# A change to a kernel

A Trainium2 kernel in raw Bass. Each change is traced through the code before it is run; then its result is given, and at the end why.

## The inputs

From the reference program:

~~~python
kernel_name = 'mk_gnn_preln_d4_gnn_r8_3bf275'
~~~

The reference program's inputs, by name, type and shape:

~~~text
x: float32 [6250, 64]
src: int32 [200000]
dst: int32 [200000]
edge_type_8: int32 [200000]
edge_weight: float32 [200000]
L0_gnn_w1: float32 [64, 64]
L0_gnn_b1: float32 [64]
L0_gnn_w2: float32 [64, 64]
L0_gnn_b2: float32 [64]
L1_gnn_W1: float32 [128, 64]
L1_gnn_b1: float32 [64]
L1_gnn_W2: float32 [64, 64]
L1_gnn_b2: float32 [64]
L2_gnn_W_self: float32 [64, 64]
L2_gnn_b_self: float32 [64]
L2_gnn_W_neigh: float32 [64, 64]
L2_gnn_b_neigh: float32 [64]
L3_gnn_basis1: float32 [4, 64, 64]
L3_gnn_comp1: float32 [8, 4]
L3_gnn_root1: float32 [64, 64]
L3_gnn_bias1: float32 [64]
L3_gnn_basis2: float32 [4, 64, 64]
L3_gnn_comp2: float32 [8, 4]
L3_gnn_root2: float32 [64, 64]
L3_gnn_bias2: float32 [64]
~~~

## The kernel

This version passes the check below. Parts that the changes do not touch are left out, as marked.

~~~python
import concourse.bass as bass
from concourse import mybir
from contextlib import ExitStack
N = 6250
E = 200000
D = 64
T = 8
NB = 4
P = 128
J = 50
NPAD = P * J
ST = 2
GH = 2
G = ST * GH
SH = P * GH
SC = ST * SH
K = 8
KD = 4
NI = -(-E // (SC * K))
NS = NI * K
EP = NS * SC
EH = EP // ST
NCH = NS * G
AW = D + T
JG = 10
NG = J // JG
# ... lines 27 to 31 left out
ROUND = 1.5 * 2.0 ** 23
# ... lines 33 to 37 left out
NGRP = -(-(NC + NPAD // WN) // P)
TP = NGRP * P
BS = P // WN
NF = 4
CW = (J + T) * WN
# ... lines 43 to 48 stand in the diff
               gcn_w1, gcn_b1, gcn_w2, gcn_b2,
               edge_w1, edge_b1, edge_w2, edge_b2,
               self_wT, self_b, neigh_wT, neigh_b,
               basis1, comp1, root1, bias1, basis2, comp2, root2, bias2, out):
    f32, f16, bf16, i32 = mybir.dt.float32, mybir.dt.float16, mybir.dt.bfloat16, mybir.dt.int32
    ALU = mybir.AluOpType
    ACT = mybir.ActivationFunctionType
    AX = mybir.AxisListType
    tab = nc.dram_tensor("node_table", [NPAD, D], f32).ap()
    ytab = nc.dram_tensor("typed_table", [NPAD * T, D], f32).ap()
    spread = nc.dram_tensor("spread_table", [EP + NPAD, AW], f32).ap()
    scans = nc.dram_tensor("scan_rows", [EP, D], f32).ap()
    flags_d = nc.dram_tensor("keep_and_type_rows", [2, EP], bf16).ap()
# ... lines 62 to 67 stand in the diff
            return ctx.enter_context(nc.sbuf_tensor(name, shape, dt))
        def sem(name):
            return ctx.enter_context(nc.semaphore(name))
        src_i = sb("src_i", [P, NCH + K * G], i32)
        srct_i = sb("srct_i", [P, NCH + K * G], i32)
        wgt_inv = sb("wgt_inv", [P, 2 * NCH])
        wgt_s, inv_s = wgt_inv[:, 0:NCH], wgt_inv[:, NCH:2 * NCH]
# ... lines 75 to 82 left out
        ax = big[:, 2 * J * D:].rearrange("p (j d) -> p j d", d=AW)
        cnt = sb("cnt", [P, J, T])
# ... lines 85 to 110 left out
        picked = sb("picked_nodes", [P, D, JB])
        ident = sb("ident", [P, P])
        lower = sb("lower", [P, P])
        iota_hi = sb("iota_hi", [P, P, HQ], f16)
        iota_r = sb("iota_r", [P, CW, HQ], f16)
        ones16 = sb("ones16", [P, 1], bf16)
# ... lines 117 to 123 stand in the diff
        eb2 = sb("eb2", [P, 1])
        wz = [sb(f"wz{n}", [P, 2, T * D]) for n in range(2)]
        tsl = sb("tsl", [P, 2, JG * D])
        zrow = 16 * AW
        zero = tsl[:, :, :].rearrange("p b n -> p (b n)")[:, 0:zrow]
        bas = [sb(f"bas{n}", [P, NB, D]) for n in range(2)]
        com = [sb(f"com{n}", [P, T, NB]) for n in range(2)]
# ... lines 131 to 138 stand in the diff
        group_t = scn[:, :, :].rearrange("p b n -> p (b n)")[0:NS // 4, 0:2 * P].bitcast(f16)
        row_h = sb("row_half", [P, J])
        row_u = sb("row_edge", [P, J])
        row_q = sb("row_pair", [P, J])
        row_k = sb("row_superchunk", [P, J])
# ... lines 144 to 150 stand in the diff
        fst_k = sb("first_steps", [CP, CK])
        fst_g = sb("first_groups", [CP, HB])
# ... lines 153 to 162 left out
        slr = sb("slot_rows", [P, 2, AW])
        slt = sb("slot_scans", [AW, 2, P])
        chk = gat[:, 0:2, :, :, :].rearrange("p k g t d -> p (k g t d)")
        cst = gat[:, :, :, :, :].rearrange("p (b x) g t d -> p b (x g t d)", b=2)
        srw = dmp[:, 0:2, :, :, :].rearrange("p k t g d -> p k (t g d)")[:, :, 0:AW]
        cuts = [KD * G * AW] + [2 * G * D] * 2 + [2 * SH] * 5
# ... lines 169 to 176 stand in the diff
        wprod = shared[:, 0:T * NB * D].rearrange("p (t b o) -> p t b o", t=T, b=NB)
        row_t = shared[:, 0:NCH]
        keep_r = shared[:, NCH:NCH + NCH // 2].bitcast(bf16)
        typ_r = shared[:, 2 * NCH:2 * NCH + NCH // 2].bitcast(bf16)
        acc = [a.bitcast(bf16).rearrange("p (j n) -> p j n", j=J + T)
               for a in (shared[:, 0:aw], big[:, x3w:x3w + aw])]
        ps = ctx.enter_context(nc.psum_tensor("ps", [P, 8 * 512], f32))
        def bank(n, w=512):
            return ps[:, 512 * n:512 * n + w]
# ... lines 186 to 191 left out
        s_const = sem("constants_made")
# ... lines 193 to 254 left out
        s_scan = sem("superchunks_scanned")
        s_back = sem("scans_transposed_back")
        s_evac = sem("scan_rows_evacuated")
        s_dump = [sem(f"scan_rows_dumped{h}") for h in range(KD // 2)]
        s_keep = [sem(f"keep_loaded{h}") for h in range(KD // 2)]
        s_axe = [sem(f"spread_rows_loaded{h}") for h in range(KD // 2)]
        s_axc = sem("spread_rows_split")
        s_cross = sem("crossing_rows_masked")
        s_crs = sem("crossing_rows_summed")
        s_mid = sem("middle_row_loaded")
        s_fil = sem("target_rows_filled")
        s_hsum = sem("edge_hidden_summed")
        s_tpr = sem("type_products_made")
# ... lines 268 to 273 stand in the diff
        s_lt = sem("node_groups_transposed")
        s_lc = sem("node_transposes_copied")
# ... lines 276 to 289 left out
        MLP = 1
# ... lines 291 to 295 left out
        def nth(q):
            return q - 1
# ... lines 298 to 317 left out
        PLAIN = [key for key in ORDER_M if key[0] not in ("y0", "y1")]
        def product_slot(key):
            return 3 if key[0] in ("ng", "r1", "r2") else 2 + PLAIN.index(key) % 2
        def slot_read(key):
            before = [n for n, other in enumerate(PLAIN[:PLAIN.index(key)]) if product_slot(other) == product_slot(key)]
# ... lines 323 to 330 left out
        def since(eng, semaphore, value):
            if not isinstance(value, int) or value > 0:
                eng.wait_ge(semaphore, value)
# ... lines 334 to 345 left out
        def eights(eng, body, lag=0, tail=0):
# ... lines 347 to 353 left out
            for c in range(NI - tail, NI):
                for n in range(K):
                    unit(c, n, lambda m: True)
            for n in range(lag):
                unit(NI, n, lambda m, n=n: m > n)
# ... lines 359 to 365 stand in the diff
            for g in range(2):
                unit(g)
# ... lines 368 to 372 left out
        def is_at(s, unit):
            return isinstance(s, int) and s == unit
# ... lines 375 to 383 left out
        def place(s, c, n, ahead):
            c1, n1 = c + (n + ahead) // K, (n + ahead) % K
# ... lines 386 to 400 left out
        def _(sp):
            sp.dma_start(src_i[:, 0:NCH], src).then_inc(s_edge, 16)
            sp.dma_start(fst[:, :].bitcast(i32).unsqueeze(2),
                         dst_row.rearrange("a (b e) -> (a b e)", e=32).rearrange("(p c e) -> p c e", c=CK, e=CH)[:, :, 0:1],
                         allow_slow_non_contiguous=True).then_inc(s_fst, 16)
            sp.dma_start(xs[:, :, :], x.rearrange("(p j) d -> p j d", j=J)).then_inc(s_x, 16)
            sp.dma_start(row_d.bitcast(i32), dst_row).then_inc(s_row, 16)
            sp.dma_start(row_p.bitcast(i32), prev_row).then_inc(s_row, 16)
# ... lines 409 to 414 stand in the diff
            for n, row in enumerate((keep_r, typ_r)):
                sp.dma_start(flags_d[n, :].rearrange("(p m) -> p m", p=P), row).then_inc(s_rowd, 16)
            sp.wait_ge(s_kpd, 16)
            sp.dma_start(keep0[0:AW, :], keep_d.rearrange("g u -> (g u)")[None, :].to_broadcast([AW, TP])).then_inc(s_kpl, 16)
            sp.wait_ge(s_zs, 1)
            for n, (w, b) in {"g1": (gcn_w1, gcn_b1), "g2": (gcn_w2, gcn_b2),
# ... lines 421 to 425 left out
                if b is not None:
                    sp.dma_start(bias[n][:, :], b[None, :].to_broadcast([P, D])).then_inc(s_w, 16)
            for h in range(ST):
                sp.dma_start(eb2[D * h:D * h + D, :], edge_b2[:, None]).then_inc(s_w, 16)
            for n, (ba, co) in enumerate(((basis1, comp1), (basis2, comp2))):
                for h in range(2):
                    sp.dma_start(bas[n][D * h:D * h + D, :, :], ba.rearrange("b i o -> i b o")).then_inc(s_w, 16)
                sp.dma_start(com[n][:, :, :], co[None, :, :].to_broadcast([P, T, NB])).then_inc(s_w, 16)
            sp.wait_ge(s_chk, 16)
            for z in range(zero_parts):
                r = min(zero_per, zero_rows - z * zero_per)
                sp.dma_start(spread[z * zero_per:z * zero_per + r, :].rearrange("(p r) d -> p (r d)", p=P),
                             zero[:, 0:r // P * AW]).then_inc(s_zero, 16)
# ... lines 439 to 441 left out
            sp.dma_start(ax, sums_d[0:NPAD, :].rearrange("(p j) d -> p j d", j=J)).then_inc(s_ax, 16)
            sp.dma_start(wgt_s, wgt).then_inc(s_wgt, 16)
            def table(q, rows):
                for g in range(NG):
                    c = slice(g * JG, g * JG + JG)
                    sp.wait_ge(s_tabrdy, (q - 1) * NG + g + 1)
                    sp.dma_start(tab.rearrange("(p j) d -> p j d", j=J)[:, c, :], rows[:, c, :]).then_inc(s_tab, 16)
            def typed_table(m):
                rows = ytab.rearrange("(p j t) d -> p j (t d)", j=J, t=T)
                for y in range(J // 5):
# ... lines 452 to 466 stand in the diff
                             ).then_inc(s_axe[h], 16)
            def load_groups(c, h):
                rows = group_d[bass.ds(c * K + h * KD, KD), :].rearrange("k e -> (k e)")[None, :].to_broadcast([P, KD * P])
                sp.dma_start(grows[:, KD * h:KD * h + KD, :].rearrange("p k e -> p (k e)"), rows).then_inc(s_grl[h], 16)
            def edge_pass(q):
                if BY_PRODUCT[q]:
                    sp.wait_ge(s_grd, 16)
                    since(sp, s_msk, products_until(q, 0, 0))
                    for h in range(2):
                        load_groups(0, h)
# ... lines 477 to 499 stand in the diff
                eights(sp, step, 0, 1)
                for h in range(2):
                    sp.wait_ge(s_dump[h], 32 * NI * q)
                sp.dma_start(mid[:, :], scans[MIDROW:MIDROW + 1, :].to_broadcast([P, D])).then_inc(s_mid, 16)
# ... lines 504 to 515 left out
            for h in range(KD // 2):
                sp.wait_ge(s_keep[h], flags_loaded(NPASS, h, 0))
            sp.wait_ge(s_out, 16 * NG)
        @block.gpsimd
        def _(pool):
            loose = {"allow_small_or_imprecise_dtypes": True}
# ... lines 522 to 531 left out
            nc.gpsimd.memset(ones[:, :], 1.0).then_inc(s_iota, 1)
            nc.gpsimd.memset(ident[:, :], 0.0)
            nc.gpsimd.memset(lower[:, :], 0.0).then_inc(s_const, 1)
            pool.wait_ge(s_const, 1)
            nc.gpsimd.affine_select(out=ident[:, :], in_=ident[:, :], compare_op=ALU.not_equal, fill=1.0,
                                    base=0, pattern=[[-1, P]], channel_multiplier=1)
            nc.gpsimd.affine_select(out=lower[:, :], in_=lower[:, :], compare_op=ALU.is_ge, fill=1.0,
                                    base=0, pattern=[[-1, P]], channel_multiplier=1).then_inc(s_const, 1)
            nc.gpsimd.memset(zero, 0.0)
            for b in bd.values():
                nc.gpsimd.memset(b[:, :], 0.0)
            for w in wz:
                nc.gpsimd.memset(w[:, :, :], 0.0)
# ... lines 545 to 554 stand in the diff
                ins.then_inc(s_cen, 1)
                pool.wait_ge(s_cen, passed[0])
            def sums(rows, result):
                w = D // 2
                while w:
                    to = ws[:, :, 0:w] if w > 1 else result.unsqueeze(2)
                    follow(nc.gpsimd.tensor_tensor(to, rows[:, :, 0:w], rows[:, :, w:2 * w], ALU.add))
                    rows, w = ws, w // 2
# ... lines 563 to 570 left out
            def gather_chunks(x):
                nc.gpsimd.indirect_dma_start(chk[:, :], None, ctab[:, :],
                                             bass.IndirectOffsetOnAxis(ap=chunk_i[:, x:x + 1], axis=0)).then_inc(s_chk, 16)
# ... lines 574 to 578 left out
            for b in range(2):
                pool.wait_ge(s_ctd[b], 16 * 2 * ST)
# ... lines 581 to 589 left out
            def edge_pass(q):
# ... lines 591 to 596 left out
                def step(s, c, k, live):
                    pool.wait_ge(s_idx, nth(q) * IDXF + s + 1)
# ... lines 599 to 609 left out
                for h in range(KD // 2):
                    pool.wait_ge(s_dump[h], 32 * NI * q)
                if q == MLP:
                    pool.wait_ge(s_endi, 1)
                for j in range(J):
                    nc.gpsimd.indirect_dma_start(es[:, j, :], None, scans[:, :],
                                                 bass.IndirectOffsetOnAxis(ap=end_i[:, j:j + 1], axis=0)
                                                 ).then_inc(s_ends[j // JG], 16)
            pool.wait_ge(s_zero, 16 * zero_parts)
            for j in range(J):
                if j % JG == 0:
# ... lines 621 to 626 stand in the diff
        def _(act):
            roots = [0]
# ... lines 629 to 632 left out
            def keep_transposed(name, g):
# ... lines 634 to 636 left out
                nc.scalar.copy(tsl[:, c % 2, :], wide(c % 2)).then_inc(s_lc, 1)
            def typed(m, g, some=range(JG)):
                for j in range(g * JG + some[0], g * JG + some[-1] + 1):
# ... lines 640 to 642 left out
                    nc.scalar.copy(ysl[:, y % 2, j % 5, :], bank(4 + j % 2)).then_inc(s_ya, 1)
            def group(g):
                return slice(g * JG, g * JG + JG)
            def edge_pass(q):
                lag = 3 if q == MLP else 1
                def step(s, c, n, live):
                    b, k = n % 2, n % KD
# ... lines 650 to 666 stand in the diff
                    if live(lag):
                        c1, n1 = lagged(c, n, lag)
                        k1 = n1 % KD
                        act.wait_ge(s_back, nth(q) * NS + s - lag + 1)
                        since(act, s_dump[k1 // 2], 16 * (nth(q) * NI * 2 + c1 * 2 + n1 // KD))
                        nc.scalar.copy(dmp[:, k1, :, :, :],
                                       bank(2 + k1 % 2, G * D).rearrange("p (g t d) -> p t g d", g=GH, t=ST)
                                       ).then_inc(s_evac, 1)
                        if k1 % 2:
                            act.wait_ge(s_evac, nth(q) * NS + s - lag + 1)
# ... lines 677 to 681 left out
            for n in range(4 * ST):
# ... lines 683 to 689 left out
                act.wait_ge(s_cte, GH * n + GH)
                rows = ctab[(n // 4 * NS + n % 4 * (NS // 4)) * 2:(n // 4 * NS + (n % 4 + 1) * (NS // 4)) * 2, :]
                act.dma_start(rows.rearrange("(s u) n -> s (u n)", u=2), cst[0:NS // 4, n % 2, :]).then_inc(s_ctd[n % 2], 16)
            act.wait_ge(s_grt, 1)
            nc.scalar.copy(group_t, bank(1)[0:NS // 4, :]).then_inc(s_grk, 1)
# ... lines 695 to 704 left out
            def keep_slot_rows(b, h, live):
# ... lines 706 to 708 left out
                nc.scalar.copy(srw[:, h, :], bank(7, AW)).then_inc(s_srw, 1)
# ... lines 710 to 734 left out
            for t in range(NG + 1):
                if t < NG:
                    act.wait_ge(s_le, PLAIN.index(("g1", t)) + 1)
# ... lines 738 to 774 left out
        def _(dve):
            v = nc.vector
            chained, roots = [0], [0]
            def link(ins):
                chained[0] += 1
                ins.then_inc(s_v, 1)
                dve.wait_ge(s_v, chained[0])
# ... lines 782 to 789 left out
            def rows(a, n=J):
# ... lines 791 to 804 left out
            def product(name, g, write):
                key = (name, g)
                dve.wait_ge(s_lm, ORDER_M.index(key) + 1)
# ... lines 808 to 910 left out
            def mask_sources(g):
                dve.wait_ge(s_chk, 16 * (g + 1))
                since(dve, s_kt, g)
                v.scalar_tensor_tensor(out=klm[:, :], in0=chk[:, 0:CH], scalar=sc_w[:, bass.ds(g, 1)], in1=chk[:, CH:2 * CH],
                                       op0=ALU.is_equal, op1=ALU.mult).then_inc(s_klm, 1)
# ... lines 916 to 923 left out
            dve.wait_ge(s_ctt, GH * 4 * ST)
            for n in range(3):
                last = v.tensor_copy(x3[:, :, n * D:n * D + D], ws[:, :, :])
                if n < 2:
                    link(last)
                    link(v.tensor_tensor(ws[:, :, :], ws[:, :, :], x3[:, :, n * D:n * D + D], ALU.subtract))
            last.then_inc(s_x3, 1)
# ... lines 931 to 940 stand in the diff
                for n in range(2):
                    for b in range(NB):
                        last = v.tensor_tensor(wprod[:, :, b, :], bas[n][:, b, :].unsqueeze(1).to_broadcast([P, T, D]),
                                               com[n][:, :, b:b + 1].to_broadcast([P, T, D]), ALU.mult)
                    link(last)
                    for h in range(2):
                        half = slice(D * h, D * h + D)
                        last = v.tensor_reduce(out=wz[n][half, h, :].rearrange("p (t o) -> p t o", t=T),
                                               in_=wprod[half, :, :, :].rearrange("p t b o -> p t o b"),
                                               axis=AX.X, op=ALU.add)
                    link(last)
            def sum_terms(b, h, live):
# ... lines 953 to 957 left out
                v.tensor_copy(slr[:, h, D:AW], bank(4 + h)[:, 3 * D:3 * D + T]).then_inc(s_sum, 1)
# ... lines 959 to 993 left out
            def split_rows(rows, c):
                def by_group(a):
                    return a[:, c, :].rearrange("p (a b) d -> p a d b", b=JB)
                for n in range(3):
                    last = v.tensor_copy(x3p[:, n, c.start // JB:c.stop // JB, :, :], by_group(rows))
                    if n < 2:
# ... lines 1000 to 1002 left out
                        rows = hs
                return last
            def mask_groups(q, s, c, n):
# ... lines 1006 to 1010 left out
                v.tensor_tensor(masks[:, n % 2, :, :], grows[:, n, :].unsqueeze(1).to_broadcast([P, JA, P]),
                                grp_id[:, :, :], ALU.is_equal).then_inc(s_msk, 1)
            def pick_nodes(q, s, c, n):
# ... lines 1014 to 1017 left out
                since(dve, s_pick, products_until(q, c, n))
                v.scalar_tensor_tensor(out=picked[:, :, :], in0=node_id[:, :].unsqueeze(1).to_broadcast([P, D, JB]),
                                       scalar=nodes[:, bass.ds(s, 1)],
                                       in1=product_bank(q, n).rearrange("p (d b) -> p d b", b=JB),
                                       op0=ALU.is_equal, op1=ALU.mult).then_inc(s_chosen, 1)
# ... lines 1023 to 1028 stand in the diff
                    if q != MLP:
                        since(dve, s_tab, 16 * NG * 2)
                        split_rows(hs, slice(0, J)).then_inc(s_x3p, 1)
                    for s in range(3):
                        mask_groups(q, s, 0, s)
                        if s == 0:
                            pick_nodes(q, 0, 0, 0)
# ... lines 1036 to 1043 stand in the diff
                        dve.wait_ge(s_gat[n], gathered(q, s, c, n))
                        v.tensor_copy(idx[:, n, :], idx_tab[q][:, bass.ds((s + K) * G, G)]).then_inc(s_idx, 1)
                        if n in BY_PRODUCT[q] and scale is not None:
                            dve.wait_ge(s_pick, products_until(q, c, n + 1))
                        if scale is not None:
                            rows4 = gat[:, n, :, :, :].rearrange("p g t d -> p (g t) d")
                            v.tensor_tensor(rows4, rows4,
                                            scale[:, bass.ds(s * G, G)].unsqueeze(2).to_broadcast([P, G, D]),
                                            ALU.mult).then_inc(s_scl, 1)
                    if q == MLP and live(0):
                        s1, c1, n1, there = place(s, c, n, 1)
# ... lines 1055 to 1082 stand in the diff
                                             scn[:, b, SH - 1:SH], ALU.mult, op).then_inc(s_scan, 1)
                    if live(0):
                        for ahead, work in ((1, pick_nodes), (3, mask_groups)):
                            s1, c1, n1, there = place(s, c, n, ahead)
                            if there and not (q == MLP and ahead == 1):
# ... lines 1088 to 1134 left out
            def scaled_sums(c):
                v.tensor_tensor(ws[:, c, :], ax[:, c, 0:D], cols(gcnf[:, c], JG), ALU.mult).then_inc(s_lin, 1)
# ... lines 1137 to 1141 left out
            v.tensor_tensor_scan(csum[:, :], ones[:, :], deg[:, :], 0.0, ALU.mult, ALU.add).then_inc(s_tot, 1)
# ... lines 1143 to 1147 left out
            for t in range(NG + 1):
# ... lines 1149 to 1160 left out
                if t > 0:
                    product("ea", t - 1, lambda c, o: v.tensor_tensor(ax[:, c, 0:D], o, rows(bias["ea"], JG), ALU.add))
                    dve.wait_ge(s_le, PLAIN.index(("ea", t - 1)) + 1)
                    dve.sem_inc(s_sprd, 1)
                    product("eb", t - 1, lambda c, o: v.tensor_copy(ws[:, c, :], o))
                    dve.wait_ge(s_le, PLAIN.index(("eb", t - 1)) + 1)
                    dve.sem_inc(s_tabrdy, 1)
                if t < NG:
                    product("g2", t, lambda c, o: v.tensor_tensor(xs[:, c, :], o, xs[:, c, :], ALU.add))
                    dve.wait_ge(s_le, PLAIN.index(("g2", t)) + 1)
                    centre(group(t))
            split_rows(ws, group(NG - 1)).then_inc(s_x3p, 1)
            for g in range(NG):
# ... lines 1174 to 1184 stand in the diff
                    norm(group(t - 1)).then_inc(s_tabrdy, 1)
                if t < NG:
# ... lines 1187 to 1200 left out
            for t in range(NG + 1):
                if t > 0:
                    norm(group(t - 1)).then_inc(s_lin, 1)
                if t < NG:
# ... lines 1205 to 1208 left out
                    dve.wait_ge(s_le, PLAIN.index(("ng", t)) + 1)
                    centre(c)
            fill_index(3)
            dve.wait_ge(s_lin, BY_VECTOR.index(("r1", 0)))
# ... lines 1213 to 1222 left out
            dve.wait_ge(s_lin, BY_VECTOR.index(("r2", 0)))
# ... lines 1224 to 1233 left out
        def _(pe):
            pe.wait_ge(s_const, 2)
# ... lines 1236 to 1245 left out
            nc.tensor.transpose(bank(2)[0:NGRP, 2 * P:3 * P], mk[:, :], ident[:, :]).then_inc(s_stp, 1)
# ... lines 1247 to 1308 left out
            def turn_sums(b, h):
                pe.wait_ge(s_sum, b + 1)
                nc.tensor.transpose(bank(4 + h)[0:AW, 2 * P:3 * P], slr[:, h, :], ident[:, :]).then_inc(s_fwd, 1)
            def turn_scans(b, h, live):
# ... lines 1313 to 1315 left out
                nc.tensor.transpose(bank(7, AW), slt[:, h, :],
                                    ident[0:AW, 0:AW]).then_inc(s_bbk, 1)
# ... lines 1318 to 1349 left out
            def turn(name, g, rows):
# ... lines 1351 to 1354 left out
                else:
                    pe.wait_ge(s_lin, BY_VECTOR.index(key) + 1)
# ... lines 1357 to 1388 left out
            def edge_pass(q):
                mlp = q == MLP
                lag = 2 if mlp else 1
# ... lines 1392 to 1397 stand in the diff
                    if groups[0] == 0:
                        pe.wait_ge(s_msk, products_until(q, c, n + 1))
                        since(pe, s_pick, picked_until(q, c, n))
# ... lines 1401 to 1407 left out
                def multiply_some(s, c, k, live, groups):
                    s1, c1, n1, there = place(s, c, k, 2)
# ... lines 1410 to 1415 left out
                def step(s, c, k, live):
                    b = k % 2
                    if live(0):
                        if wgt_tab[q] is not None:
                            pe.wait_ge(s_scl, scaled * NS + s + 1)
# ... lines 1421 to 1426 left out
                        else:
                            since(pe, s_scan, nth(q) * NS + s - 1)
                        pe.sem_inc(s_go_pe, 1)
                        for g in range(GH):
                            last = nc.tensor.transpose(by_edge(bank(b, SH), g),
# ... lines 1432 to 1456 stand in the diff
                        b1 = (k - lag) % 2
                        pe.wait_ge(s_scan, nth(q) * NS + s - lag + 1)
                        since(pe, s_evac, nth(q) * NS + s - lag - 1)
                        pe.sem_inc(s_go_pe, 1)
                        for g in range(GH):
# ... lines 1462 to 1470 left out
            for t in range(NG + 1):
# ... lines 1472 to 1480 left out
                if t + 1 < NG:
                    turn("g1", t + 1, ws)
# ... lines 1483 to 1492 stand in the diff
            edge_pass(2)
            for t in range(NG + 1):
# ... lines 1495 to 1512 left out
def kernel(**inputs):
# ... lines 1514 to 1525 left out
    before = _np.concatenate([_np.full(1, -1, dst.dtype), dst[:-1]])
# ... lines 1527 to 1547 left out
~~~

## The check

Each version is built for the chip and then run in the instruction-level simulator with its race detector on. The run must end, and the outputs must be finite and agree with the reference within bounds. A version can fail by a data race, a semaphore race, a deadlock, NaN or inf, wrong values, a read of memory that it has not written, or a refusal by the build. The simulator fills memory that was never written with NaN and refuses most reads of bytes that still belong to an earlier tile. The race detector takes semaphore waits and drains, with what follows from them, as order. Queue order serves between TensorE's matmuls and transposes, except in the row-tile case below; on another engine it does not order a compute instruction's write after an earlier compute instruction's read, whatever the distance. It also counts as data races, when nothing orders them, two engines on one PSUM bank and 32-partition quadrant, reads included; two matmuls from different row tiles of one tiling mode into one bank and quadrant; and two Pool instructions in which different Q7 cores both read or both write the same 16 partitions, the cores being counted from each operand's start partition. A wait on an engine's compute instruction covers its earlier compute instructions. Most reads of SBUF or PSUM bytes last written under another tensor's name are refused, padding included.

## Change 1, to the kernel above

~~~diff
--- before.py
+++ after.py
@@ -43,6 +43,9 @@
 SLOTS = TP * WN
 JB = 5
 JA = J // JB
+SEC = 8
+TILE_AT = 3
+TILE_LOADS = 8 + 4
 BY_PRODUCT = {1: (1, 4, 6), 2: (0, 1, 2, 4, 5, 6), 3: (), 4: ()}
 MIDROW = (EH - SH * 2) * ST + (P - 1) * 2 * G + G + GH - 1
 def gnn_kernel(nc, x, src, dst, typ, wgt, dst_row, prev_row, typ_row,
@@ -62,6 +65,7 @@
     ctab = nc.dram_tensor("chunk_table", [NC, NF * CH], f32).ap()
     keep_d = nc.dram_tensor("step_keeps", [NGRP, P], bf16).ap()
     group_d = nc.dram_tensor("node_group_rows", [NS, P], f16).ap()
+    edge_counts = nc.dram_tensor("boundary_counts", [ST * SEC * T, 1], f32).ap()
     sums_d = nc.dram_tensor("slot_sums", [NPAD + SLOTS, AW], f32).ap()
     with ExitStack() as ctx:
         def sb(name, shape, dt=f32):
@@ -117,7 +121,11 @@
         zeroes = sb("zeroes", [P, 1])
         nid = sb("nid", [P, J])
         typc = sb("typc", [P, 1])
-        pair = sb("pair", [P, ST])
+        typq = sb("typq", [P, 1])
+        codes = sb("codes", [P, SEC, ST])
+        pair = sb("pair", [P, SEC * ST])
+        bnd_i = sb("boundary_targets", [ST * SEC, 1], i32)
+        bnd_v = sb("boundary_values", [ST * SEC * T, 1])
         ones = sb("ones", [P, J])
         bd = {n: sb(f"bd_{n}", [P, P]) for n in ("g1", "g2", "ea", "eb", "sf", "ng", "r1", "r2", "w2")}
         bias = {n: sb(f"bias_{n}", [P, D]) for n in ("g1", "g2", "ea", "sf", "ng", "r1", "r2")}
@@ -131,8 +139,6 @@
         idx = sb("idx", [P, K, G], i32)
         gat = sb("gat", [P, K, GH, ST, D])
         flags = sb("flags", [P, 2, KD, SH], bf16)
-        keep = flags[:, 0, :, :]
-        typb = flags[:, 1, :, :]
         keep8 = flags[:, :, :, :].rearrange("p r k n -> p (r k) n")
         dmp = sb("dmp", [P, KD, ST, GH, D])
         scn = sb("scn", [P, 2, SH])
@@ -144,7 +150,7 @@
         cross = sb("cross", [P, J])
         mid = sb("mid", [P, D])
         share = sb("share", [P, JG, D])
-        crow = [sb(f"crow{n}", [P, P]) for n in range(2)]
+        crow = sb("crow", [P, P])
         oh = sb("oh", [P, 2, HB // HQ, P, HQ], f16)
         ol = sb("ol", [P, 2, HB // HQ, CW, HQ], f16)
         fst = sb("first_targets", [CP, CK])
@@ -169,8 +175,10 @@
         shared = sb("shared", [P, max(sum(cuts), 2 * 5 * T * D)])
         at = [sum(cuts[:n]) for n in range(len(cuts))]
         axe = shared[:, 0:cuts[0]].rearrange("p (k t g d) -> p k t g d", k=KD, t=ST, g=GH)
-        axf, axl = (shared[:, a:a + c].rearrange("p (b g t d) -> p b g t d", b=2, g=GH, t=ST)
-                    for a, c in zip(at[1:3], cuts[1:3]))
+        axf = shared[:, at[1]:at[1] + cuts[1]].rearrange("p (b g t d) -> p b g t d", b=2, g=GH, t=ST)
+        tile_x = shared[:, at[2]:at[2] + G * SEC * T].rearrange("p (g t q d) -> p g t q d", g=GH, t=ST, q=SEC)
+        tile_f = oh[:, :, :, :, :].rearrange("p b q w i -> p (b q w i)").bitcast(bf16)[:, 0:2 * SH].rearrange(
+            "p (n e) -> p n e", n=2)
         fil, fit, tpr, hsm, zed = (shared[:, a:a + c].rearrange("p (b n) -> p b n", b=2)
                               for a, c in zip(at[3:], cuts[3:]))
         ysl = shared[:, 0:2 * 5 * T * D].rearrange("p (b j n) -> p b j n", b=2, j=5)
@@ -268,6 +276,15 @@
         s_relu = sem("edge_hidden_rectified")
         s_mlp = sem("edge_mlp_multiplied")
         s_zed = sem("edge_mlp_rectified")
+        s_bnd = sem("boundary_targets_loaded")
+        s_bgt = sem("boundary_counts_gathered")
+        s_binv = sem("boundary_counts_inverted")
+        s_bwr = sem("boundary_counts_written")
+        s_bld = sem("boundary_counts_loaded")
+        s_til = sem("section_tiles_loaded")
+        s_tit = sem("section_tiles_transposed")
+        s_tif = sem("section_counts_filled")
+        s_tic = sem("section_counts_carried")
         s_wsum = sem("inverse_counts_summed")
         s_wev = sem("inverse_counts_kept")
         s_lin = sem("node_features_ready")
@@ -359,7 +376,7 @@
         def lagged(c, n, lag):
             return (c if n >= lag else c - 1), (n - lag) % K
         def flags_loaded(q, h, i):
-            return 32 * (nth(q) * NI + (NI if q > MLP else 0) + i)
+            return 32 * (nth(q) * NI + i)
         def dense(eng, body, trail):
             def unit(g):
                 body(g, lambda m: not isinstance(g, int) or g >= m, lambda m: not isinstance(g, int) or g + m < NGRP)
@@ -409,6 +426,8 @@
             sp.dma_start(row_t.bitcast(i32), typ_row).then_inc(s_row, 16)
             sp.dma_start(dst_e.bitcast(i32), dst).then_inc(s_row, 16)
             sp.dma_start(typ_e.bitcast(i32), typ).then_inc(s_row, 16)
+            sp.dma_start(bnd_i[:, :].unsqueeze(2), dst_row.rearrange("(a b) m -> a b m", b=P // (ST * SEC))[:, 0:1, 0:1],
+                         allow_slow_non_contiguous=True).then_inc(s_bnd, 16)
             sp.wait_ge(s_kpt, 1)
             sp.dma_start(keep_d, keep_t[:, :]).then_inc(s_kpd, 16)
             sp.wait_ge(s_flag, 1)
@@ -452,15 +471,24 @@
                     c = 5 * y + 5
                     sp.wait_ge(s_ya, m * J + c)
                     sp.dma_start(rows[:, 5 * y:c, :], ysl[:, y % 2, :, :]).then_inc(s_yd[y % 2], 16)
-            def load_flags(s, h, n_rows, w):
-                slots = keep8[:, KD * h:KD * h + KD, :] if n_rows == 1 else flags[:, :, 2 * h:2 * h + 2, :]
+            def load_flags(s, h):
+                slots = keep8[:, KD * h:KD * h + KD, :]
                 for n in range(ST):
-                    row = flags_d[0:n_rows, bass.ds(n * EH + s * SH, w * SH)][None, :, :].to_broadcast([D, n_rows, w * SH])
-                    if n_rows == 1:
-                        to = slots[D * n:D * n + D, :, :].rearrange("d k n -> d (k n)").unsqueeze(1)
-                    else:
-                        to = slots[D * n:D * n + D, :, :, :].rearrange("d r k n -> d r (k n)")
+                    row = flags_d[0:1, bass.ds(n * EH + s * SH, KD * SH)][None, :, :].to_broadcast([D, 1, KD * SH])
+                    to = slots[D * n:D * n + D, :, :].rearrange("d k n -> d (k n)").unsqueeze(1)
                     sp.dma_start(to, row).then_inc(s_keep[h], 16)
+            def load_tile(c):
+                rows = spread[0:NS * SC, D:AW].rearrange("(q z p k r) d -> z k r p q d", q=SEC // 2, z=NI, p=P, k=2)
+                for odd in range(2):
+                    z, k = (odd * NI + c) // 2, (odd * NI + c) % 2
+                    for r in range(G):
+                        to = tile_x[:, r % GH, r // GH, :, :].rearrange("p (q o) d -> p o q d", o=2)
+                        sp.dma_start(to[:, odd, :, :], rows[bass.ds(z, 1), bass.ds(k, 1), r, :, :, :]).then_inc(s_til, 16)
+                for t in range(ST):
+                    for n in range(2):
+                        rows = flags_d[n:n + 1, t * EH:t * EH + EH].rearrange("a (q c e) -> a c q e", q=SEC, c=NI)
+                        row = rows[0, bass.ds(c, 1), :, :].rearrange("c q e -> q c e").to_broadcast([SEC, T, SH])
+                        sp.dma_start(tile_f[t * SEC * T:(t + 1) * SEC * T, n, :], row).then_inc(s_til, 16)
             def load_spread(s, h):
                 sp.dma_start(axe[:, 2 * h:2 * h + 2, :, :, :].rearrange("p k t g d -> p (k t g d)"),
                              spread[bass.ds(s * SC, 2 * SC), :].rearrange("(p r) d -> p (r d)", p=P)
@@ -477,23 +505,27 @@
                 if q == MLP:
                     sp.wait_ge(s_scat, 16 * J)
                 for h in range(2):
+                    load_flags(KD * h, h)
                     if q == MLP:
-                        load_flags(2 * h, h, 2, 2)
                         load_spread(2 * h, h)
-                    else:
-                        load_flags(KD * h, h, 1, KD)
+                if q == MLP:
+                    load_tile(0)
+                    sp.wait_ge(s_binv, 1)
+                    sp.dma_start(edge_counts.rearrange("(a t) n -> a (t n)", t=T), slr[0:ST * SEC, 1, 0:T]).then_inc(s_bwr, 16)
+                    sp.wait_ge(s_bwr, 16)
+                    sp.dma_start(bnd_v[:, :], edge_counts).then_inc(s_bld, 16)
                 def within(s):
                     return not isinstance(s, int) or s < NS
                 def step(s, c, n, live):
-                    if q != MLP and n % KD == 0 and live(KD) and within(s + KD):
+                    if n % KD == 0 and live(KD) and within(s + KD):
                         sp.wait_ge(s_scan, nth(q) * NS + s)
-                        load_flags(s + KD, 1 - n // KD, 1, KD)
+                        load_flags(s + KD, 1 - n // KD)
                     if q == MLP and n % 2 == 0 and within(s + KD):
                         sp.wait_ge(s_axc, s + 2)
                         load_spread(s + KD, n // 2 % 2)
-                    if q == MLP and n % 2 and within(s - 1 + KD):
-                        sp.wait_ge(s_scan, nth(q) * NS + s + 1)
-                        load_flags(s - 1 + KD, n // 2 % 2, 2, 2)
+                    if q == MLP and n == TILE_AT + 2 and (not isinstance(c, int) or c + 1 < NI):
+                        sp.wait_ge(s_tpr, c + 1)
+                        load_tile(c + 1)
                     if BY_PRODUCT[q] and n % KD == KD - 1 and (not isinstance(c, int) or c + 1 < NI):
                         since(sp, s_msk, products_until(q, c, n + 1))
                         load_groups(c + 1, n // KD)
@@ -545,10 +577,9 @@
             nc.gpsimd.memset(src_i[:, NCH:], 0)
             nc.gpsimd.memset(srct_i[:, NCH:], 0).then_inc(s_zs, 1)
             nc.gpsimd.iota(nid[:, :], [[1, J]], base=EP, channel_multiplier=J, **loose)
-            nc.gpsimd.iota(typc[:, :], [[0, 1]], base=T - D, channel_multiplier=1, **loose)
-            for n in range(ST):
-                last = nc.gpsimd.memset(crow[n][:, :], 0.0)
-            last.then_inc(s_const, 1)
+            nc.gpsimd.iota(typc[:, :], [[0, 1]], base=0, channel_multiplier=1, **loose)
+            nc.gpsimd.iota(codes[:, :, :], [[1, SEC], [SEC, ST]], base=0, channel_multiplier=0, **loose)
+            nc.gpsimd.memset(crow[:, :], 0.0).then_inc(s_const, 1)
             passed = [0]
             def follow(ins):
                 passed[0] += 1
@@ -621,6 +652,9 @@
                     pool.wait_ge(s_sprd, j // JG + 1)
                 nc.gpsimd.indirect_dma_start(spread[:, :], bass.IndirectOffsetOnAxis(ap=start_i[:, j:j + 1], axis=0),
                                              ax[:, j, :], None).then_inc(s_scat, 16)
+            pool.wait_ge(s_bnd, 16)
+            nc.gpsimd.indirect_dma_start(slr[0:ST * SEC, 0, :], None, sums_d[0:NPAD, :],
+                                         bass.IndirectOffsetOnAxis(ap=bnd_i[:, 0:1], axis=0)).then_inc(s_bgt, 16)
             for q in range(1, NPASS):
                 edge_pass(q)
         @block.scalar
@@ -650,17 +684,17 @@
                     if q == MLP and live(0):
                         act.wait_ge(s_axe[k // 2], 16 * (c * 2 + n // KD + 1))
                         since(act, s_turn, nth(q) * NS + s - 1)
-                        for to, first in ((axf, 0), (axl, T)):
-                            last = nc.scalar.copy(to[:, b, :, :, :].rearrange("p g t d -> p t g d"),
-                                                  axe[:, k, :, :, first:first + D])
-                        last.then_inc(s_axc, 1)
+                        nc.scalar.copy(axf[:, b, :, :, :].rearrange("p g t d -> p t g d"), axe[:, k, :, :, 0:D]).then_inc(s_axc, 1)
                     if q == MLP and live(2):
                         act.wait_ge(s_mlp, s - 1)
-                        act.wait_ge(s_wsum, s - 1)
                         since(act, s_scan, nth(q) * NS + s - 3)
                         nc.scalar.activation(zed[:, b, :], bank(6, SH), ACT.Relu,
                                              bias=eb2[:, 0:1]).then_inc(s_zed, 1)
-                        nc.scalar.copy(inv_s[:, bass.ds((s - 2) * G, G)], bank(6)[:, SH:SH + G]).then_inc(s_wev, 1)
+                    if q == MLP and live(0) and n - 3 == TILE_AT:
+                        act.wait_ge(s_wsum, c + 1)
+                        nc.scalar.copy(inv_s.rearrange("p (q c m) -> p q c m", q=SEC, c=NI)[:, :, bass.ds(c, 1), :],
+                                       bank(6)[:, SH:SH + SEC * G].rearrange("p (q m) -> p q m", q=SEC).unsqueeze(2)
+                                       ).then_inc(s_wev, 1)
                     if q == MLP and live(1):
                         act.wait_ge(s_hsum, s)
                         nc.scalar.activation(hsm[:, 1 - b, :], hsm[:, 1 - b, :], ACT.Relu).then_inc(s_relu, 1)
@@ -931,10 +965,11 @@
             def fill_index(q):
                 v.tensor_copy(idx[:, :, :].rearrange("p k g -> p (k g)"), idx_tab[q][:, 0:K * G]).then_inc(s_idx, K)
             dve.wait_ge(s_const, 3)
-            link(v.tensor_scalar(typc[D:P, :], typc[D:P, :], -float(D), None, ALU.add))
-            link(v.memset(pair[:, :], 0.0))
-            for n in range(ST):
-                link(v.memset(pair[D * n:D * n + D, n:n + 1], 1.0))
+            link(v.tensor_scalar(typq[:, :], typc[:, :], 1.0 / T, -(T - 1) / (2.0 * T), ALU.mult, ALU.add))
+            link(v.tensor_scalar(typq[:, :], typq[:, :], ROUND, None, ALU.add))
+            link(v.tensor_scalar(typq[:, :], typq[:, :], ROUND, None, ALU.subtract))
+            link(v.scalar_tensor_tensor(out=typc[:, :], in0=typq[:, :], scalar=-float(T), in1=typc[:, :], op0=ALU.mult, op1=ALU.add))
+            link(v.tensor_scalar(pair[:, :], codes[:, :, :].rearrange("p q t -> p (q t)"), typq[:, 0:1], None, ALU.is_equal))
             dve.wait_ge(s_w, 16 * n_w)
             link(v.tensor_tensor(bd["ea"][:, :], bd["ea"][:, :], bd["eb"][:, :], ALU.subtract))
             def typed_weights():
@@ -1023,6 +1058,19 @@
                 dve.wait_ge(s_chosen, products_until(q, c, n + 1))
                 v.tensor_reduce(out=gat[:, n, GH - 1, ST - 1, :], in_=picked[:, :, :], axis=AX.X,
                                 op=ALU.add).then_inc(s_pick, 1)
+            def section_counts(s, c):
+                if is_at(s, TILE_AT):
+                    dve.wait_ge(s_bld, 16)
+                dve.wait_ge(s_tit, c + 1)
+                dve.wait_ge(s_til, 16 * TILE_LOADS * (c + 1))
+                since(dve, s_tic, c)
+                v.tensor_tensor_scan(fit[:, 0, :], tile_f[:, 0, :], bank(4 + TILE_AT % 2)[:, SH:2 * SH], bnd_v[:, 0:1],
+                                     ALU.mult, ALU.add).then_inc(s_tif, 1)
+                dve.wait_ge(s_tif, c + 1)
+                v.tensor_copy(bnd_v[:, 0:1], fit[:, 0, SH - 1:SH]).then_inc(s_tic, 1)
+                since(dve, s_wsum, c)
+                v.scalar_tensor_tensor(out=tpr[:, 0, :], in0=tile_f[:, 1, :], scalar=typc[:, 0:1],
+                                       in1=fit[:, 0, :], op0=ALU.is_equal, op1=ALU.mult).then_inc(s_tpr, 1)
             def edge_pass(q):
                 scale = wgt_tab[q]
                 if BY_PRODUCT[q]:
@@ -1036,8 +1084,9 @@
                 link(v.memset(scn[:, 1, SH - 1:SH], 0.0))
                 if q == MLP:
                     dve.wait_ge(s_crs, 1)
-                    v.tensor_copy(fil[:, 1, SH - 1:SH], bank(6, 1))
-                    link(v.tensor_copy(fit[:, 1, SH - 1:SH], ps[:, 512 * 6 + 1:512 * 6 + 2]))
+                    link(v.tensor_copy(fil[:, 1, SH - 1:SH], bank(6, 1)))
+                if q == MLP + 2:
+                    dve.wait_ge(s_wev, NI)
                 def step(s, c, n, live):
                     b = n % 2
                     if live(0):
@@ -1055,28 +1104,29 @@
                         if there:
                             pick_nodes(q, s1, c1, n1)
                         dve.wait_ge(s_turn, nth(q) * NS + s + 1)
-                        dve.wait_ge(s_keep[n // 2 % 2], flags_loaded(q, n // 2 % 2, c * 2 + n // KD + 1))
+                        dve.wait_ge(s_keep[n // KD], flags_loaded(q, n // KD, c + 1))
                         since(dve, s_fil, s)
-                        v.tensor_tensor_scan(fil[:, b, :], keep[:, n % KD, :], bank(4 + b, SH),
-                                             fil[:, 1 - b, SH - 1:SH], ALU.mult, ALU.add)
-                        v.tensor_tensor_scan(fit[:, b, :], keep[:, n % KD, :], bank(4 + b)[:, SH:2 * SH],
-                                             fit[:, 1 - b, SH - 1:SH], ALU.mult, ALU.add).then_inc(s_fil, 1)
+                        v.tensor_tensor_scan(fil[:, b, :], keep8[:, n, :], bank(4 + b, SH),
+                                             fil[:, 1 - b, SH - 1:SH], ALU.mult, ALU.add).then_inc(s_fil, 1)
                         dve.wait_ge(s_fil, s + 1)
                         since(dve, s_mlp, s - 1)
                         v.tensor_tensor(hsm[:, b, :], bank(b, SH), fil[:, b, :], ALU.add).then_inc(s_hsum, 1)
-                        since(dve, s_wsum, s - 1)
-                        v.scalar_tensor_tensor(out=tpr[:, b, :], in0=typb[:, n % KD, :], scalar=typc[:, 0:1],
-                                               in1=fit[:, b, :], op0=ALU.is_equal, op1=ALU.mult
-                                               ).then_inc(s_tpr, 1)
+                        if is_at(s, 0):
+                            dve.wait_ge(s_bgt, 16)
+                            link(v.tensor_scalar(slr[0:ST * SEC, 1, 0:T], slr[0:ST * SEC, 0, D:AW], 1.0, None, ALU.max))
+                            v.reciprocal(slr[0:ST * SEC, 1, 0:T], slr[0:ST * SEC, 1, 0:T]).then_inc(s_binv, 1)
+                        if n == TILE_AT:
+                            section_counts(s, c)
                     if live(1):
                         c1, n1 = lagged(c, n, 1)
+                        kept = keep8[:, n1, :]
                         if q == MLP:
                             dve.wait_ge(s_zed, s)
-                            values, kept, op = zed[:, 1 - b, :], keep[:, n1 % KD, :], ALU.max
+                            values, op = zed[:, 1 - b, :], ALU.max
                         else:
                             dve.wait_ge(s_turn, nth(q) * NS + s)
                             dve.wait_ge(s_keep[n1 // KD], flags_loaded(q, n1 // KD, c1 + 1))
-                            values, kept, op = bank(1 - b, SH), keep8[:, n1, :], ALU.add
+                            values, op = bank(1 - b, SH), ALU.add
                         since(dve, s_scan, nth(q) * NS + s - 1)
                         since(dve, s_back, nth(q) * NS + s - 2)
                         v.tensor_tensor_scan(scn[:, 1 - b, :], kept, values,
@@ -1174,11 +1224,7 @@
                 c = group(g)
                 link(v.tensor_tensor(share[:, :, :], ax[:, c, 0:D], cols(cross[:, c], JG), ALU.mult))
                 link(v.tensor_reduce(out=picked[:, :, g], in_=share[:, :, :].rearrange("p j d -> p d j"), axis=AX.X, op=ALU.add))
-            link(v.tensor_tensor(cnt[:, :, :], ax[:, :, D:AW], cross[:, :].unsqueeze(2).to_broadcast([P, J, T]), ALU.mult))
-            link(v.tensor_reduce(out=crow[0][:, D:P], in_=picked[:, :, 0:NG], axis=AX.X, op=ALU.add))
-            v.tensor_copy(crow[1][:, D:P - T], crow[0][:, D + T:P])
-            v.tensor_reduce(out=crow[1][:, P - T:P], in_=cnt[:, :, :].rearrange("p j t -> p t j"), axis=AX.X,
-                            op=ALU.add).then_inc(s_cross, 1)
+            v.tensor_reduce(out=crow[:, D:P], in_=picked[:, :, 0:NG], axis=AX.X, op=ALU.add).then_inc(s_cross, 1)
             edge_pass(1)
             for t in range(NG + 1):
                 if t > 0:
@@ -1392,6 +1438,19 @@
                 scaled = sum(w is not None for w in wgt_tab[:q])
                 def by_edge(a, g):
                     return a.rearrange("d (p g) -> d g p", g=GH)[:, g, :]
+                def turn_tile(c):
+                    pe.wait_ge(s_til, 16 * TILE_LOADS * (c + 1))
+                    for g in range(GH):
+                        last = nc.tensor.transpose(by_edge(bank(4 + TILE_AT % 2)[:, SH:2 * SH], g),
+                                                   tile_x[:, g, :, :, :].rearrange("p t q d -> p (t q d)"), ident[:, :])
+                    last.then_inc(s_tit, 1)
+                def sum_tile(c):
+                    pe.wait_ge(s_tpr, c + 1)
+                    for g in range(GH):
+                        to = bank(6)[:, SH:SH + SEC * G].rearrange("p (q g t) -> p g q t", q=SEC, g=GH)
+                        last = nc.tensor.matmul(to[:, g, :, :], by_edge(tpr[:, 0, :], g),
+                                                pair[:, :].rearrange("p (q t) -> p q t", q=SEC), start=True, stop=True)
+                    last.then_inc(s_wsum, 1)
                 def multiply_rows(s, c, n, groups=range(JA)):
                     if n not in BY_PRODUCT[q]:
                         return
@@ -1432,25 +1491,27 @@
                                                        gat[:, k, g, :, :].rearrange("p t d -> p (t d)"), ident[:, :])
                         if mlp:
                             pe.wait_ge(s_axc, s + 1)
-                            since(pe, s_tpr, s - 1)
+                            since(pe, s_fil, s - 1)
+                            if k == TILE_AT + 2:
+                                pe.wait_ge(s_tif, c + 1)
+                            if k == TILE_AT:
+                                turn_tile(c)
                             pe.sem_inc(s_go_pe, 1)
-                            for to, rows in ((bank(4 + b, SH), axf), (bank(4 + b)[:, SH:2 * SH], axl)):
-                                for g in range(GH):
-                                    last = nc.tensor.transpose(by_edge(to, g), rows[:, b, g, :, :].rearrange("p t d -> p (t d)"),
-                                                               ident[:, :])
+                            for g in range(GH):
+                                last = nc.tensor.transpose(by_edge(bank(4 + b, SH), g),
+                                                           axf[:, b, g, :, :].rearrange("p t d -> p (t d)"), ident[:, :])
                         last.then_inc(s_turn, 1)
                     multiply_some(s, c, k, live, range(0, 4 if mlp else 5))
                     if mlp and live(1):
                         pe.wait_ge(s_relu, s)
-                        since(pe, s_wev, s - 1)
+                        since(pe, s_zed, s - 1)
+                        if live(0) and k == TILE_AT + 2:
+                            sum_tile(c)
+                        if live(0) and k == TILE_AT + 3:
+                            pe.wait_ge(s_wev, c + 1)
                         pe.sem_inc(s_go_pe, 1)
                         nc.tensor.matmul(bank(6, SH), bd["w2"][:, :], hsm[:, 1 - b, :],
                                          start=True, stop=True).then_inc(s_mlp, 1)
-                        pe.wait_ge(s_tpr, s)
-                        for g in range(GH):
-                            last = nc.tensor.matmul(bank(6)[:, SH + ST * g:SH + ST * g + ST], by_edge(tpr[:, 1 - b, :], g),
-                                                    pair[:, :], start=True, stop=True)
-                        last.then_inc(s_wsum, 1)
                     if mlp:
                         multiply_some(s, c, k, live, range(4, 7))
                     if live(lag):
@@ -1483,10 +1544,7 @@
                     multiply("g1", t + 1)
             pe.wait_ge(s_le, plain_until("eb"))
             pe.wait_ge(s_cross, 1)
-            for n in range(2):
-                last = nc.tensor.matmul(ps[:, 512 * 6 + n:512 * 6 + n + 1], crow[n][:, :], ones[:, 0:1],
-                                        start=True, stop=True)
-            last.then_inc(s_crs, 1)
+            nc.tensor.matmul(bank(6, 1), crow[:, :], ones[:, 0:1], start=True, stop=True).then_inc(s_crs, 1)
             edge_pass(1)
             products("sf", hs)
             pe.wait_ge(s_le, plain_until("sf"))
~~~

### Trace

1. Hunks in order.
- Constants `SEC = 8`, `TILE_AT = 3`, `TILE_LOADS = 12`.
- DRAM `edge_counts` [128,1].
- SBUF `typq`, `codes`, a wider `pair` [128,16], `bnd_i`, `bnd_v`.
- Names `keep`, `typb` and one `crow` removed.
- `axl` becomes `tile_x` (in `shared`); `tile_f` views `oh`.
- Nine semaphores; `flags_loaded` made uniform.
- SP: `bnd_i` load, `load_flags` for every pass, `load_tile`, and a count round trip through DRAM.
- Pool: iotas, one `crow`, a gather into `slr[0:16, 0, :]`.
- ACT: one `axf` copy; `inv_s` copied once per chunk.
- DVE: `typq`/`typc`/`pair`, `section_counts`, `s_binv`, one `fil` scan per step, a wait on `s_wev`.
- PE: `turn_tile` (bank 5, upper half), `sum_tile` (bank 6 from column 256), changed waits, one crossing matmul.

2. Geometry. NI = ceil(200000/4096) = 49, NS = 392, EP = 200704, EH = 100352. EH/SEC = 12544 = 49·256, so each of 16 sections holds 49 tiles of SH edges. Section q, tile c is step 49q + c of its half. In `load_spread`, a pair of steps stores row p·8 + k·4 + t·2 + g. `load_tile` splits rows as (q' 4, z 49, p 128, k 2, r 4): 4·49·128·8 = 200704. For section 2q'+odd, the step is 98q' + 49·odd + c. Its pair is 49q' + (49·odd+c)//2 and its parity (49·odd+c)%2, the code's `z` and `k`. Maximum z is (49+48)//2 = 48, in bounds. r%2 = g and r//2 = t match `tile_x`. Loads: 2·4 + 2·2 = 12.

3. Are the DMA operands legal? `to[:, odd, :, :]` is [128,4,8] against [1,1,128,4,8]. `tile_f[...]` is [64,256] against [8,8,256]. Element counts and order agree (4096; 16384), and the partition stays in dim 0 on SBUF. Whether the builder demands identical shapes, or lowers `//` and `%` of a loop value, no printed line shows. The Trainium skill does not say. This remains uncertainty, not a shown fault.

4. Section starts. `dst_row` has 1568 edges per row; 8 rows make 12544. `[:, 0:1, 0:1]` after `(a b) m`, b=8, gives the first target of each of 16 sections, ordered t·8+q. Pool waits `s_bnd`, after its earlier `s_sprd` waits; those follow DVE work on `ax`, itself loaded from `sums_d`. The gather of `sums_d` is therefore ordered. DVE waits `s_bgt`, takes max 1, links, and takes the reciprocal. SP waits `s_binv`, writes `edge_counts`, waits `s_bwr` 16, and loads `bnd_v`; DVE waits `s_bld` at s=3. The code inverting `ax[:, :, D:AW]` itself is left out.

5. Can SP stall everything at `s_binv`? DVE step 0 needs flags, spread rows, masks and gathers. The first two were issued before that wait, as was group loading. `s_binv` is reached inside DVE step 0 and needs nothing SP issues later. No cycle.

6. Type codes. typc = p. p/8 − 7/16 for p = 8k+r is k + r/8 − 0.4375, within ±0.4375 of k, so the ROUND pair gives k. Then typc = p − 8k. `codes[q,t]` = q + 8t; typq = 8t + q for partition t·64+q·8+d. `pair` selects column 2q+t. The iotas precede the `crow` memset carrying the third `s_const`, which DVE awaits.

7. Flags. At n=4, SP loads s+4 into half 0 after `s_scan` ≥ s; at n=0 with c≥1 it loads half 1. Each half gets 1+48 = 49 loads per pass, 32 each: `flags_loaded` = 32(nth·49+i). Last iteration, c=48: n=4 gives s+4 = 392, refused by `within`. Slots being overwritten held s−4..s−1, whose `fil` and output scans precede the counted scan. The MLP step waits `flags_loaded(q, n // KD, c + 1)` before `keep8[:, n, :]`, so a read cannot beat its load.

8. Tile buffers. PE at k=3 waits `s_til` 192(c+1), transposes both g and increments `s_tit`. DVE waits both, scans to `fit`, increments `s_tif`, waits it, copies the last column to `bnd_v`, and forms `tpr`, incrementing `s_tpr`. SP at n=5 waits `s_tpr` ≥ c+1 and reloads. For c=0 that is 1, then loads to 384; at c=48 no load. `fit` in tile c+1 is overwritten after `s_til` 192(c+2), which followed `s_tpr` c+1, covering the read of `fit`. `tpr` is guarded by `s_wsum` c, `bnd_v` by `s_tif` and `s_tic`. Each `s_til` batch starts after both waiters passed the former one.

9. Does bank 5 collide? DVE reads its upper half after step 3. PE step 4 writes bank 4. PE step 5 writes bank 5, having waited `s_tif` ≥ c+1 and `s_fil` ≥ s−1, which cover both reads. The PSUM page of the Trainium skill requires guarding by bank and quadrant; these waits do it. `turn_tile` at step 3 follows `s_fil` ≥ s−1, thus the read for step 1.

10. Bank 6. PE iteration 5 waits `s_zed` ≥ 4 (ACT read of step 3 finished), waits `s_tpr`, writes columns 256..287 and then 0..255. ACT iteration 6 waits `s_mlp` 5 for the relu and `s_wsum` for the `inv_s` copy. PE iteration 6 waits `s_zed` 5 and `s_wev` 1 before rewriting. ACT reaches both reads without PE iteration 6: it needs `s_turn` 5 and `s_scan` 3. For c=24, s=197, the counts are 196 and 25. The start=True matmuls use disjoint columns and never accumulate; cleared bits leave data intact.

11. Output layout. Columns 4q+2g+t copy to `inv_s` [(49q+c)·4 + 2g+t], the order `scale` uses with `gat` as (g t). DVE waits `s_wev` 49 at q=3, before inverse counts scale a relation pass, since q=2 is the remaining non-relation pass; `wgt_tab` is left out.

12. Removed waits. Did `s_tpr`/`s_wsum` guard `fil[:, b, :]`? At step s the write follows the hidden-sum read of step s−2. DVE at s−1 waits `s_zed` ≥ s−1, which goes through `s_mlp` and `s_relu` to `s_hsum` ≥ s−1. Closed. `hsm` is held by `s_mlp` ≥ s−1. `zed` is held by `s_scan` ≥ s−3.

13. `tile_x` occupies 256 of the 512 floats that `axl` had, words 1664..1919 of `shared`. `tile_f` needs 512 bf16 in `oh`, last used for earlier one-hot work; SP starts after `s_scat`, far behind it. SBUF growth is tiny and `crow` gives 512 bytes back. `crow` still has columns 64..127 reduced and the rest zero, and `fil[:, 1, 255]` is linked.

14. Nothing printed leads to a fault. The riskiest access is the single-buffered tile reload, closed by `sp.wait_ge(s_tpr, c + 1)`, with bank 5 closed by `pe.wait_ge(s_tif, c + 1)`. The residual risk is a build refusal of the unmatched shapes or of the dynamic `//` and `%`, then hidden conventions on counts. A pass is expected.

Verdict before the run: it passes the check (chance of passing: 70 in 100).

### Result

The version passed the check. It also gave the right result on a Trainium2 chip.

## Why change 1 passed

A near version failed with a data race:

~~~text
PsumBankConflict: PSUM bank conflict (core 0): DVE READ(ps) and the earlier PE WRITE(ps) both use PSUM bank 4, partitions 0-31, and nothing orders them: the earlier instruction is PE instruction #11431 and engine DVE is only synchronized with PE instructions through #11429.
Prior Instruction I-11218 :  PE Matmult out=[dt.float32@ps_set+2305:[[4096, 64], [2, 128]]] in=[dt.float32@ident_set:[[128, 128], [1, 128]], dt.float32@shared_set+1728:[[5120, 128], [1, 64]]] start_tensor_calc=True stop_tensor_calc=True is_transpose=True tile_size=(128, 64) tile_position=(0, 0)  update:S[section_tiles_transposed]++1
[cut]
~~~

From that version to this one (the hunks that bear on the fault; 8 others are left out):

~~~diff
--- before.py
+++ after.py
@@ -44,7 +44,7 @@
 JB = 5
 JA = J // JB
-SEC = 4
-TILE_AT = (2, 4)
-TILE_LOADS = 8 + 2 * SEC
+SEC = 8
+TILE_AT = 3
+TILE_LOADS = 8 + 4
 BY_PRODUCT = {1: (1, 4, 6), 2: (0, 1, 2, 4, 5, 6), 3: (), 4: ()}
 MIDROW = (EH - SH * 2) * ST + (P - 1) * 2 * G + G + GH - 1
@@ -1059,19 +1059,17 @@
                 v.tensor_reduce(out=gat[:, n, GH - 1, ST - 1, :], in_=picked[:, :, :], axis=AX.X,
                                 op=ALU.add).then_inc(s_pick, 1)
-            def section_counts(s, c, u):
-                if is_at(s, TILE_AT[0]):
+            def section_counts(s, c):
+                if is_at(s, TILE_AT):
                     dve.wait_ge(s_bld, 16)
-                    before = bnd_v[:, 0:1]
-                else:
-                    before = fit[0:sec_n, 1 - u, SH - 1:SH]
-                dve.wait_ge(s_tit, 2 * c + u + 1)
+                dve.wait_ge(s_tit, c + 1)
                 dve.wait_ge(s_til, 16 * TILE_LOADS * (c + 1))
-                since(dve, s_tif, 2 * c + u)
-                v.tensor_tensor_scan(fit[0:sec_n, u, :], tile_f[:, 0, u * SH:u * SH + SH], bank(4 + u)[0:sec_n, SH:2 * SH],
-                                     before, ALU.mult, ALU.add).then_inc(s_tif, 1)
-                dve.wait_ge(s_tif, 2 * c + u + 1)
-                since(dve, s_wsum, 2 * c + u - 1)
-                v.scalar_tensor_tensor(out=tpr[0:sec_n, u, :], in0=tile_f[:, 1, u * SH:u * SH + SH], scalar=typc[0:sec_n, 0:1],
-                                       in1=fit[0:sec_n, u, :], op0=ALU.is_equal, op1=ALU.mult).then_inc(s_tpr, 1)
+                since(dve, s_tic, c)
+                v.tensor_tensor_scan(fit[:, 0, :], tile_f[:, 0, :], bank(4 + TILE_AT % 2)[:, SH:2 * SH], bnd_v[:, 0:1],
+                                     ALU.mult, ALU.add).then_inc(s_tif, 1)
+                dve.wait_ge(s_tif, c + 1)
+                v.tensor_copy(bnd_v[:, 0:1], fit[:, 0, SH - 1:SH]).then_inc(s_tic, 1)
+                since(dve, s_wsum, c)
+                v.scalar_tensor_tensor(out=tpr[:, 0, :], in0=tile_f[:, 1, :], scalar=typc[:, 0:1],
+                                       in1=fit[:, 0, :], op0=ALU.is_equal, op1=ALU.mult).then_inc(s_tpr, 1)
             def edge_pass(q):
                 scale = wgt_tab[q]
@@ -1441,18 +1439,16 @@
                 def by_edge(a, g):
                     return a.rearrange("d (p g) -> d g p", g=GH)[:, g, :]
-                def turn_tile(c, u):
+                def turn_tile(c):
                     pe.wait_ge(s_til, 16 * TILE_LOADS * (c + 1))
-                    since(pe, s_tif, 2 * c + u - 1)
                     for g in range(GH):
-                        rows = tile_x[:, u, g, :, :, :].rearrange("p t q d -> p (t q d)")
-                        last = nc.tensor.transpose(by_edge(bank(4 + u)[0:sec_n, SH:2 * SH], g), rows, ident[:, :])
+                        last = nc.tensor.transpose(by_edge(bank(4 + TILE_AT % 2)[:, SH:2 * SH], g),
+                                                   tile_x[:, g, :, :, :].rearrange("p t q d -> p (t q d)"), ident[:, :])
                     last.then_inc(s_tit, 1)
-                def sum_tile(c, u):
-                    pe.wait_ge(s_tpr, 2 * c + u + 1)
-                    since(pe, s_wev, 2 * c + u - 1)
+                def sum_tile(c):
+                    pe.wait_ge(s_tpr, c + 1)
                     for g in range(GH):
-                        to = bank(6)[:, SH + u * SEC * G:SH + (u + 1) * SEC * G].rearrange("p (q g t) -> p g q t", q=SEC, g=GH)
-                        last = nc.tensor.matmul(to[:, g, :, :], by_edge(tpr[0:sec_n, u, :], g),
-                                                pair[0:sec_n, :].rearrange("p (q t) -> p q t", q=SEC), start=True, stop=True)
+                        to = bank(6)[:, SH:SH + SEC * G].rearrange("p (q g t) -> p g q t", q=SEC, g=GH)
+                        last = nc.tensor.matmul(to[:, g, :, :], by_edge(tpr[:, 0, :], g),
+                                                pair[:, :].rearrange("p (q t) -> p q t", q=SEC), start=True, stop=True)
                     last.then_inc(s_wsum, 1)
                 def multiply_rows(s, c, n, groups=range(JA)):
@@ -1497,4 +1493,8 @@
                             pe.wait_ge(s_axc, s + 1)
                             since(pe, s_fil, s - 1)
+                            if k == TILE_AT + 2:
+                                pe.wait_ge(s_tif, c + 1)
+                            if k == TILE_AT:
+                                turn_tile(c)
                             pe.sem_inc(s_go_pe, 1)
                             for g in range(GH):
@@ -1502,15 +1502,15 @@
                                                            axf[:, b, g, :, :].rearrange("p t d -> p (t d)"), ident[:, :])
                         last.then_inc(s_turn, 1)
-                        if mlp and k in TILE_AT:
-                            turn_tile(c, TILE_AT.index(k))
                     multiply_some(s, c, k, live, range(0, 4 if mlp else 5))
                     if mlp and live(1):
                         pe.wait_ge(s_relu, s)
                         since(pe, s_zed, s - 1)
+                        if live(0) and k == TILE_AT + 2:
+                            sum_tile(c)
+                        if live(0) and k == TILE_AT + 3:
+                            pe.wait_ge(s_wev, c + 1)
                         pe.sem_inc(s_go_pe, 1)
                         nc.tensor.matmul(bank(6, SH), bd["w2"][:, :], hsm[:, 1 - b, :],
                                          start=True, stop=True).then_inc(s_mlp, 1)
-                    if mlp and live(0) and k - 1 in TILE_AT:
-                        sum_tile(c, TILE_AT.index(k - 1))
                     if mlp:
                         multiply_some(s, c, k, live, range(4, 7))
~~~

The riskiest bank sharing is at step 3. `turn_tile` writes columns `SH:2 * SH` of bank 5 while the DVE `fil` scan of that same step reads `bank(4 + b, SH)`, also bank 5. Different columns do not help: the PSUM page and the checker both go by bank and quadrant. Protection comes from position. `turn_tile(c)` is issued before the `axf` transposes whose `last.then_inc(s_turn, 1)` the DVE awaits, and a wait on an engine's compute instruction covers its earlier compute instructions. Before it, `since(pe, s_fil, s - 1)` holds PE until step 1's read of bank 5 is done. After it, `pe.wait_ge(s_tif, c + 1)` at k = 5 keeps PE out until the section scan has read.

The near version called `turn_tile` at k = 2, bank 4, after `last.then_inc(s_turn, 1)`. Its message fits: offset 2305 = 4·512 + 257 is the g = 1 tile transpose, and DVE is synchronised only through #11429, two before #11431. The DVE read is likely step 2's `fil` scan, which needed only `s_turn`.

The trace in hindsight. The forecast was right, but step 9, the deciding bank step, closed only part of the risk. It says "these waits do it". At s = 3, `s_fil` ≥ 2 covers the reads of steps 0 and 1, and `s_tif` acts only at k = 5. Neither orders the tile transposes against step 3's own `fil` read of bank 5; the `s_turn` increment issued after them does. Step 14 repeats it with "with bank 5 closed by `pe.wait_ge(s_tif, c + 1)`". The bank 6 and single-buffer steps recount correctly. The build settled step 3's doubt about operand shapes and the `//` and `%` indices. Step 11 partly rests on `wgt_tab`, left out, and guesses which pass q = 2 is.

To carry over. When PE gets an extra write into a PSUM bank whose other columns another engine reads, check that the write is issued before the increment that releases that reader, as well as after the bank's previous reads.
